# A change to a kernel

A Trainium2 kernel in raw Bass. Each change is traced through the code before it is run; then its result is given, and at the end why.

## The inputs

From the reference program:

~~~python
kernel_name = 'mk_xattn_ffn_d1_seqx_r4_41db5a'
~~~

The reference program's inputs, by name, type and shape:

~~~text
x: float32 [8, 256, 256]
ctx_1024: float32 [8, 120, 256]
mask_SxS2_bk1: bool [256, 120]
mask_BxS2_bf0: bool [8, 120]
L0_xattn_Wq: float32 [256, 256]
L0_xattn_bq: float32 [256]
L0_xattn_Wk: float32 [256, 256]
L0_xattn_bk: float32 [256]
L0_xattn_Wv: float32 [256, 256]
L0_xattn_bv: float32 [256]
L0_xattn_Wo: float32 [256, 256]
L0_xattn_bo: float32 [256]
L0_ffn_router_w: float32 [256, 8]
L0_ffn_router_b: float32 [8]
L0_ffn_expert_w: float32 [8, 256, 256]
L0_ffn_expert_b: float32 [8, 256]
~~~

## The kernel

This version passes the check below. Parts that the changes do not touch are left out, as marked.

~~~python
from contextlib import ExitStack
import concourse.bass as bass
from concourse import mybir
F32 = mybir.dt.float32
F32R = mybir.dt.float32r
BF16 = mybir.dt.bfloat16
U8 = mybir.dt.uint8
U32 = mybir.dt.uint32
I32 = mybir.dt.int32
ALU = mybir.AluOpType
ACT = mybir.ActivationFunctionType
AX_X = mybir.AxisListType.X
P = 128
BIG = float(2 ** 100)
EPS = 1e-5
def xattn_moe_kernel(nc, x, ctx_in, attn_mask, key_mask, Wq, Wk, Wv, Wo, bq_bk, bv, bo,
                     router_w, router_b, expert_w, expert_b, out):
    B, T, D = x.shape
    S = key_mask.shape[0] - 8
    E = router_w.shape[1]
# ... lines 21 to 23 left out
    KC = D // P
# ... lines 25 to 29 left out
    NT = B * TH
    M0 = 8
    SB = B - 2
    NS = SB * TH
    NB = NS + E - 1
    EP = E // 2
    NU = TH * EP
    HR = 8
    CW = D + 4
    C_RS, C_NB, C_GATE, C_ID = D, D + 1, D + 2, D + 3
    CAPR = P + NS * P
    U0 = CAPR // P
# ... lines 42 to 45 left out
    with es:
        def sb(name, shape, dt=F32):
            return es.enter_context(nc.sbuf_tensor(name, shape, dt))
# ... lines 49 to 54 left out
        ind8 = sb("ind8", [P, 8])
        ind = sb("ind", [P, 2])
        iota8 = sb("iota8", [P, E])
# ... lines 58 to 72 left out
        am8 = sb("am8", [P, T], U8)
        kp8 = sb("kp8", [P, B], U8)
        amf = sb("amf", [P, T], BF16)
        kpf = sb("kpf", [P, B])
        xr = sb("xr", [P, NT, CW])
# ... lines 78 to 95 left out
        tT = sb("tT", [P, B, KC, T], BF16)
# ... lines 97 to 116 left out
        utri = sb("utri", [P, P], BF16)
        onesb = sb("onesb", [P, P], BF16)
        tri8 = sb("tri8", [P, E, E])
        j128 = sb("j128", [P, E, NS])
        jblk = sb("jblk", [P, NB])
        jrow = sb("jrow", [P, NB])
        zer = sb("zer", [P, CW])
        oh = sb("oh", [P, NT, E], BF16)
        cum = sb("cum", [P, NS + 1, E], BF16)
        tot = sb("tot", [P, E])
        cmpn = sb("cmpn", [P, E, NS])
# ... lines 128 to 133 left out
        slot = sb("slot", [P, NS], U32)
        done = sb("done", [P, NB, E + 1])
        mine = sb("mine", [P, NB, E])
        place = sb("place", [P, NB, E])
        bef = sb("bef", [P, NB])
        be = sb("be", [P, NB], I32)
        ra = sb("ra", [P, NB], I32)
        hb = sb("hb", [P, HR, CW])
        hnb = sb("hnb", [P, 2, D])
        ob = e_nat[:, 0:HR, :]
# ... lines 144 to 149 stand in the diff
        mx8 = sb("mx8", [P, TH, 8])
        ix8 = sb("ix8", [P, TH, 8], U32)
        ixf = sb("ixf", [P, TH])
        lc = sb("lc", [P, TH, E])
# ... lines 154 to 156 left out
        dT = sb("dT", [E, T])
        ps = [es.enter_context(nc.psum_tensor(f"ps{i}", [P, 512], F32)) for i in range(8)]
        TR, PJ, OV = ps[0], ps[1], ps[7]
        MX = [ps[2], ps[3]]
        ST = [ps[4], ps[5]]
        RT = ps[6]
        RTk = RT[:, :].rearrange("p (k t) -> p k t", k=KC)
        TRk = TR[:, :].rearrange("p (k t) -> p k t", k=KC)
        PJk = PJ[:, :].rearrange("p (k t) -> p k t", k=KC)
        OVg = OV[:, :].rearrange("p (g t) -> p g t", g=2)
# ... lines 167 to 188 stand in the diff
        def unit(u):
            b, n = SB + u // NU, u % NU
            return b, n // TH, n % TH, UB[u]
        TURN = [MX[0][:, 0:D], MX[1][:, 0:D]]
        PROD = [ST[0][:, 0:D], ST[1][:, 0:D]]
# ... lines 194 to 196 left out
        def _(sp):
            def load(b):
                sp.dma_start(xr[:, tiles(b), 0:D], x[b].rearrange("(h p) d -> p h d", p=P)).then_inc(s(f"d_x{b}"), 16)
            load(0)
            sp.dma_start(ctxs[:, 0, :, :], ctx_in[:, 0, :, :]).then_inc(s("d_c0"), 16)
            sp.dma_start(bqk[:, :, :], bq_bk).then_inc(s("d_bqk"), 16)
            sp.dma_start(am8[:, :], attn_mask).then_inc(s("d_mk"), 16)
            sp.dma_start(kp8[:, :], key_mask).then_inc(s("d_mk"), 16)
            load(1)
            sp.dma_start(bv_b[:, :], bv.partition_broadcast(P)).then_inc(s("d_bias"), 16)
            sp.dma_start(bo_b[:, :], bo.partition_broadcast(P)).then_inc(s("d_bias"), 16)
            sp.dma_start(rb_b[:, :], router_b.partition_broadcast(P)).then_inc(s("d_bias"), 16)
            sp.dma_start(eb[:, :], expert_b).then_inc(s("d_bias"), 16)
            sp.dma_start(r_nat[:, :, :], router_w.rearrange("(k p) e -> p k e", p=P)).then_inc(s("d_bias"), 16)
# ... lines 211 to 215 left out
            sp.wait_ge(s("c_dve"), 2)
            sp.dma_start(rows_d.rearrange("(e r) d -> r e d", e=E)[0:P],
                         zer[:, :].unsqueeze(1).to_broadcast([P, E, CW])).then_inc(s("d_z"), 16)
            sp.wait_ge(s("g_e"), EP)
# ... lines 220 to 225 left out
            sp.wait_ge(s("g_e"), KC * EP)
            sp.wait_ge(s("v_be"), 2)
            sp.wait_ge(s("d_z"), 16)
            sp.wait_ge(s("d_sc"), 16 * NS)
            for j in range(NB):
                load_block(j)
            for t in range(NS, NT):
                sp.wait_ge(s("v_dn"), (t // TH - SB) * NU + (EP - 1) * TH + t % TH + 1)
                sp.dma_start(out[t // TH, (t % TH) * P:(t % TH + 1) * P, :], xr[:, t, 0:D]).then_inc(s("d_out"), 16)
            for i in range(HR):
                sp.wait_ge(s(f"d_o{i}"), 16 * len([j for j in range(NB) if j % HR == i]))
            sp.wait_ge(s("d_out"), 16 * (NT - NS))
        @block.gpsimd
        def _(pool):
            c = s("c_pool")
            pool.memset(identf[:, :], 0.0).then_inc(c, 1)
            pool.memset(identb[:, :], 0.0).then_inc(c, 1)
# ... lines 243 to 265 stand in the diff
            pool.affine_select(out=idm[:, :], in_=idm[:, :], compare_op=ALU.not_equal, fill=1.0,
# ... lines 267 to 283 stand in the diff
                    pool.wait_ge(s("v_xn"), b)
                pool.tensor_tensor(rs1[:, :], ve1[:, :], mhalf[:, :], ALU.pow).then_inc(s("g_r1"), 1)
            def add_bo(b):
                if b == 0:
                    pool.wait_ge(s("d_bias"), 16 * 5)
                pool.wait_ge(s("v_xn"), b + 1)
                pool.tensor_tensor(xr[:, tiles(b), 0:D], xr[:, tiles(b), 0:D], bo_b[:, :].unsqueeze(1).to_broadcast([P, TH, D]),
                                   ALU.add).then_inc(s("g_xbo"), 1)
            def rsqrt2(b):
                pool.wait_ge(s("v_ve2"), b + 1)
                pool.tensor_tensor(xr[:, tiles(b), C_RS], ve2[:, :], mhalf[:, :], ALU.pow).then_inc(s("g_r2"), 1)
            def scatter(b):
                if b == 0:
                    pool.wait_ge(s("d_z"), 16)
                pool.wait_ge(s("v_slot"), b + 1)
                for t in range(TH * b, TH * b + TH):
                    pool.indirect_dma_start(rows_d, bass.IndirectOffsetOnAxis(ap=slot[:, t:t + 1], axis=0),
                                            xr[:, t, :], None).then_inc(s("d_sc"), 16)
            def store_block(j):
                pool.wait_ge(s("v_by"), j + 1)
                pool.indirect_dma_start(out_rows, bass.IndirectOffsetOnAxis(
                    ap=hb[:, j % HR, C_ID:C_ID + 1].bitcast(U32), axis=0), ob[:, j % HR, :], None,
                    bounds_check=B * T - 1, oob_is_err=False).then_inc(s(f"d_o{j % HR}"), 16)
            def split_expert_bias():
                pool.wait_ge(s("d_eb"), 32)
                pool.wait_ge(s("g_e"), 4)
                pool.tensor_copy(ebp[0:1, :, :], ebn[0:1, :, :]).then_inc(s("g_eb"), 1)
                pool.wait_ge(s("g_eb"), 1)
                pool.tensor_copy(ebp[32:33, :, :], ebn[32:33, :, :]).then_inc(s("g_eb"), 1)
# ... lines 313 to 316 left out
            def split_experts(n):
                k, e0 = n // EP, 2 * (n % EP)
                pool.wait_ge(s("d_e"), 16 * (k + 1))
                pool.tensor_copy(eH[:, k, e0:e0 + 2, :], e_nat[:, e0:e0 + 2, :]).then_inc(s("g_eH"), 1)
                pool.wait_ge(s("g_eH"), n + 1)
                pool.tensor_tensor(eL[:, k, e0:e0 + 2, :], e_nat[:, e0:e0 + 2, :],
                                   eH[:, k, e0:e0 + 2, :].bitcast(F32), ALU.subtract).then_inc(s("g_e"), 1)
            def ctx_split(b):
                if b >= 3:
                    pool.wait_ge(s("p_v"), b - 2)
                pool.tensor_copy(cH[:, b % 3, :, :], ctxs[:, b, :, :]).then_inc(s("g_cH"), 1)
                pool.wait_ge(s("g_cH"), b)
                pool.tensor_tensor(cL[:, b % 3, :, :], ctxs[:, b, :, :], cH[:, b % 3, :, :].bitcast(F32),
                                   ALU.subtract).then_inc(s("g_cL"), 1)
            def mask_table(b):
                pool.tensor_scalar(tT[:, b, :, :], amf[:, :].unsqueeze(1).to_broadcast([P, KC, T]),
                                   kpf[:, b:b + 1], None, ALU.add).then_inc(s("g_tT"), 1)
            def keys_masked(b):
                pool.wait_ge(s("a_kH"), KC * (b + 1))
                if b >= 3:
                    pool.wait_ge(s("p_st"), 2 * NQ * (b - 2))
                both = ind[:, :].unsqueeze(2).to_broadcast([P, 2, S])
                for m in range(KC):
                    a = pool.tensor_tensor(kbH[:, b % 3, m, :, :],
                                           kH[:, m, :].bitcast(F32).unsqueeze(1).to_broadcast([P, 2, S]), both, ALU.mult)
                a.then_inc(s("g_kbH"), 1)
                pool.wait_ge(s("v_kL"), b + 1)
                for m in range(KC):
# ... lines 345 to 380 stand in the diff
                 B + 1: [[13, 14], [15, 16], [17], [18], [19], [20], [], []]}
        DENSE = {B + 1: [[], [], [0], [1], [2], [3], [4], [5]]}
        SUMS = {B + 1: [[], [], [], [0], [1], [2], [3], [4, 5]]}
        LOADS = {B: [[0, 1, 2], [3, 4], [5, 6], [7, 8], [9, 10], [11, 12], [13, 14], [15, 16]],
                 B + 1: [[17, 18], [], [], [], [], [], [], []]}
        def at(table, i, f):
            return table[i][f] if i in table else []
        def left(table, n):
            return range(max(sum(table[B + 1], [])) + 1, n)
# ... lines 390 to 392 left out
        RTb = RT[:, 0:KC * T // 2].bitcast(BF16).rearrange("p (c t) -> p c t", c=KC)
        @block.tensor
        def _(pe):
# ... lines 396 to 407 left out
            def a_keys(b):
                pe.wait_ge(s("v_cL") if b == 0 else s("g_cL"), max(b, 1))
                for m in range(KC):
                    t = three(PJ[:, m * S:(m + 1) * S],
                              (lambda k: wH[:, 1, k, m * P:(m + 1) * P], lambda k: wL[:, 1, k, m * P:(m + 1) * P]),
                              (lambda k: cH[:, b % 3, k, :], lambda k: cL[:, b % 3, k, :]))
                t.then_inc(s("p_k"), 1)
            def a_values(b):
                if b == 0:
                    pe.wait_ge(s("v_w"), 3)
                t = three(TR[0:S, 0:D], (lambda k: cH[:, b % 3, k, :], lambda k: cL[:, b % 3, k, :]),
                          (lambda k: wH[:, 2, k, :], lambda k: wL[:, 2, k, :]))
                t.then_inc(s("p_v"), 1)
            def a_x_turn(b):
                pe.wait_ge(s("v_xn"), b + 1)
                turn4(lambda h, k: xn[:, h, k * P:(k + 1) * P]).then_inc(s("p_xT"), 1)
            def a_queries(b):
                pe.wait_ge(s("v_xL"), b + 1)
                if b == 0:
                    pe.wait_ge(s("v_w"), 2)
                for m in range(KC):
                    t = three(PJk[:, m, :],
                              (lambda k: wH[:, 0, k, m * P:(m + 1) * P], lambda k: wL[:, 0, k, m * P:(m + 1) * P]),
                              (lambda k: xH[:, k, :], lambda k: xL[:, k, :]))
                t.then_inc(s("p_q"), 1)
            def mx(b, i):
# ... lines 434 to 440 stand in the diff
                    if n >= 1:
                        pe.wait_ge(s("v_mx"), 2 * n - 1 + rr)
                    pe.matmul(MX[rr][:, 0:G * S], tT[:, b, 0, h * P:(h + 1) * P],
                              idm[:, :].unsqueeze(1).to_broadcast([P, G, S]), start=True, stop=False)
                for c in range(KC):
                    for rr in range(2):
                        rows = tile_row(2 * rp + rr)
                        t = pe.matmul(MX[rr][:, c * 2 * S:(c + 1) * 2 * S], qH[rows, b % 3, c, h * P:(h + 1) * P],
                                      kbH[rows, b % 3, c, :, :], start=False, stop=(c == KC - 1))
                        if c == KC - 1:
                            t.then_inc(s("p_mx"), 1)
# ... lines 452 to 457 left out
            def st(b, g):
                n = NQ * b + g
                rp, e = g // 2, g % 2
                if g == 0:
                    pe.wait_ge(s("a_T"), b + 1)
                    pe.wait_ge(s("g_kbL"), b + 1)
                    pe.wait_ge(s("v_qL"), b + 1)
                for rr in range(2):
                    if n >= 1:
                        pe.wait_ge(s("a_exp"), 2 * n - 1 + rr)
# ... lines 468 to 476 left out
            def pv(b, g):
                n = NQ * b + g
                pe.wait_ge(s("a_exp"), 2 * n + 2)
                pe.wait_ge(s("v_va"), b + 1)
# ... lines 481 to 507 left out
            def c_hidden_turn(b):
                pe.wait_ge(s("a_hn"), b + 1)
                turn4(lambda h, k: hn[:, h, k * P:(k + 1) * P]).then_inc(s("p_hT"), 1)
            def c_logits(b):
# ... lines 512 to 514 left out
                if b > SB:
                    pe.wait_ge(s("v_acc"), b - SB)
# ... lines 517 to 532 left out
            def r_gates_turn(b):
                pe.wait_ge(s("v_dsp"), b - SB + 1)
                if b > SB:
                    pe.wait_ge(s("v_acc"), b - SB)
# ... lines 537 to 539 left out
            def r_bias(b):
                pe.wait_ge(s("a_dT"), b - SB + 1)
# ... lines 542 to 551 left out
            def block_step(j):
                if j < NB:
                    pe.wait_ge(s("a_hb"), j + 1)
                    if j == 0:
                        pe.wait_ge(s("v_mx"), 2 * NP * B)
# ... lines 557 to 561 left out
                if j >= 2:
# ... lines 563 to 565 left out
                    if m == 0:
                        pe.wait_ge(s("a_exp"), 2 * NQ * B)
                        pe.wait_ge(s("g_eb"), 3)
                        pe.wait_ge(s("g_e"), KC * EP)
# ... lines 570 to 578 left out
            def dense_unit(u):
                b, p, h, bank = unit(u)
                if u == 0:
                    pe.wait_ge(s("g_e"), KC * EP)
                if u % NU == 0:
                    pe.wait_ge(s("v_hL"), b + 1)
                if u == 0:
                    pe.wait_ge(s("a_ov"), 2 * B)
                if bank is PJ:
                    pe.wait_ge(s("v_x1"), B)
                if bank is TR:
                    pe.wait_ge(s("v_hL"), B)
                before = [w for w in range(u) if UB[w] is bank]
                if before:
                    pe.wait_ge(s("v_dn"), before[-1] + 1)
                hi, lo = hidden_buf(b)
                three(bank[:, :].rearrange("p (e d) -> p e d", e=2),
                      (lambda k: hi[:, k, h * P:(h + 1) * P], lambda k: lo[:, k, h * P:(h + 1) * P]),
                      (lambda k: eH[:, k, 2 * p:2 * p + 2, :], lambda k: eL[:, k, 2 * p:2 * p + 2, :])).then_inc(s("p_dn"), 1)
# ... lines 598 to 604 stand in the diff
                for f in range(NF):
# ... lines 606 to 620 stand in the diff
                        if isM:
                            mx(M, 0)
                        if isA:
# ... lines 624 to 629 stand in the diff
                            c_logits(R)
                    if f == 2:
                        if isC:
                            c_out_turn(C)
                        if isS:
                            st(i, 1)
                    if f == 3:
                        if isM:
                            mx(M, 1)
                        if isS:
                            pv(i, 0)
                        if isA:
                            read("v_va", A)
# ... lines 643 to 648 stand in the diff
                        if isC:
                            read("v_xL", A)
                            c_norm_turn(C)
                        if isA:
# ... lines 653 to 659 stand in the diff
                        if isC:
                            read("v_qL", A)
                            c_project(C)
                        if isR and R >= SB:
                            r_gates_turn(R)
                    if f == 6:
                        if isS:
                            st(i, 3)
                        if isR and R < SB:
# ... lines 669 to 674 stand in the diff
                        if isS:
                            pv(i, 2)
# ... lines 677 to 682 stand in the diff
                    for j in at(STEPS, i, f):
                        block_step(j)
            for j in left(STEPS, NB + 2):
# ... lines 686 to 689 left out
        def _(act):
            def block_part(j):
                if j < NB:
# ... lines 693 to 695 left out
                    act.activation(hnb[:, j % 2, :], hb[:, j % HR, 0:D], ACT.Identity, scale=hb[:, j % HR, C_RS:C_RS + 1],
                                   bias=hb[:, j % HR, C_NB:C_NB + 1]).then_inc(s("a_hb"), 1)
                if 1 <= j <= NB:
# ... lines 699 to 702 left out
                    act.activation(bH[:, m % 3, :, :], TURN[m % 2], ACT.Copy).then_inc(s("a_bH"), 1)
            def exp(b, g):
                n = NQ * b + g
                for rr in range(2):
# ... lines 707 to 709 left out
                    act.activation(pr[:, (2 * g + rr) % PR, :, :], ST[rr][0:S, :], ACT.Exp, scale=SCALE).then_inc(s("a_exp"), 1)
            def out_copy(b, half):
# ... lines 712 to 714 left out
                act.activation(ou[:, 2 * half:2 * half + 2, :], OVg, ACT.Copy).then_inc(s("a_ov"), 1)
            def keys_high(b):
                act.wait_ge(s("p_k"), b + 1)
                if b >= 1:
                    act.wait_ge(s("v_kL"), b)
                    act.wait_ge(s("g_kbH"), b)
                for m in range(KC):
                    act.activation(kH[:, m, :], PJ[:, m * S:(m + 1) * S], ACT.Identity,
                                   bias=bqk[:, 1, m:m + 1]).then_inc(s("a_kH"), 1)
            def x_high(b):
                act.wait_ge(s("p_xT"), b + 1)
                if b >= 1:
                    act.wait_ge(s("p_q"), b)
                act.activation(xH[:, :, :], TR[:, :], ACT.Copy).then_inc(s("a_xH"), 1)
            def queries_high(b):
                act.wait_ge(s("p_q"), b + 1)
                for m in range(KC):
                    act.activation(qH[:, b % 3, m, :], PJk[:, m, :], ACT.Identity,
                                   bias=bqk[:, 0, m:m + 1]).then_inc(s("a_qH"), 1)
            def gate_exp(b):
                act.wait_ge(s("v_lc"), b + 1)
                act.activation(le[:, :, :], lc[:, :, :], ACT.Exp).then_inc(s("a_le"), 1)
            def norm_high(b):
# ... lines 738 to 740 left out
                act.activation(oH[:, :, :], TR[:, :], ACT.Copy).then_inc(s("a_onH"), 1)
            def hidden_high(b):
# ... lines 743 to 745 left out
                act.activation(hidden_buf(b)[0][:, :, :], TR[:, :], ACT.Copy).then_inc(s("a_hH"), 1)
            def max_copy(b):
                act.wait_ge(s("p_T"), b + 1)
                act.activation(tT[0:M0, b, :, :], RTb[0:M0], ACT.Copy).then_inc(s("a_T"), 1)
            def hidden(b):
# ... lines 751 to 753 left out
                for h in range(TH):
                    t = TH * b + h
                    a = act.activation(hn[:, h, :], xr[:, t, 0:D], ACT.Identity, scale=xr[:, t, C_RS:C_RS + 1],
                                       bias=xr[:, t, C_NB:C_NB + 1])
                a.then_inc(s("a_hn"), 1)
# ... lines 759 to 764 stand in the diff
                act.activation(wH[:, i, :, :], w_nat[:, i, :, :], ACT.Copy).then_inc(s("a_w"), 1)
            act.dma_start(w_nat[:, 1, :, :], Wk).then_inc(s("d_w1"), 16)
            act.dma_start(w_nat[:, 0, :, :], Wq).then_inc(s("d_w0"), 16)
            act.dma_start(w_nat[:, 2, :, :], Wv).then_inc(s("d_w2"), 16)
            act.dma_start(ctxs[:, 1:B, :, :], ctx_in[:, 1:B, :, :]).then_inc(s("d_c1"), 16)
            act.dma_start(w_nat[:, 3, :, :], Wo).then_inc(s("d_w3"), 16)
            weight_high(0)
            act.wait_ge(s("d_c0"), 16)
            act.activation(cH[:, 0, :, :], ctxs[:, 0, :, :], ACT.Copy).then_inc(s("a_cH"), 1)
# ... lines 774 to 779 stand in the diff
                for f in range(NF):
# ... lines 781 to 790 stand in the diff
                        exp(i, 1)
                    if f == 3 and isA:
                        x_high(A)
                    if f == 4:
                        if isS:
                            exp(i, 2)
                        if isR:
                            gate_exp(R)
                        if isC:
                            norm_high(C)
                        if isA:
                            queries_high(A)
                    if f == 5:
                        if isS:
                            out_copy(i, 0)
                        if isR and R >= SB:
                            gates_copy(R)
# ... lines 808 to 815 stand in the diff
                        if isC:
                            hidden(C)
                    for j in at(STEPS, i, f):
                        block_part(j)
                if i == -1:
                    act.activation(rH[:, :, :], r_nat[:, :, :], ACT.Copy).then_inc(s("a_r"), 1)
            for j in left(STEPS, NB + 3):
                block_part(j)
        @block.vector
        def _(v):
            cnt = [0]
            def link(ins):
# ... lines 828 to 839 stand in the diff
                link(i)
                for h in range(TH):
                    i = v.bn_aggr(mvt[:, h, :], stt[:, h, :])
                link(i)
                v.tensor_scalar(vet[:, :], mvt[:, :, 1], EPS, None, ALU.add).then_inc(s(name), 1)
            def ln1_stats(b):
# ... lines 846 to 848 left out
                ln_stats(lambda h: xr[:, TH * b + h, 0:D], st1, mv1, ve1, "v_ve1")
            def ln1_apply(b):
                v.wait_ge(s("g_r1"), b + 1)
                if b >= 1:
                    v.wait_ge(s("p_xT"), b)
                for h in range(TH):
                    i = v.tensor_scalar(xn[:, h, :], xr[:, TH * b + h, 0:D], mv1[:, h, 0:1], rs1[:, h:h + 1],
                                        ALU.subtract, ALU.mult)
                i.then_inc(s("v_xn"), 1)
            def keys_low(bn):
                v.wait_ge(s("a_kH"), KC * (bn + 1))
                if bn >= 2:
                    v.wait_ge(s("g_kbL"), bn - 1)
                for m in range(KC):
                    i = v.scalar_tensor_tensor(out=kL[:, bn % 2, m, :], in0=PJ[:, m * S:(m + 1) * S],
                                               scalar=bqk[:, 1, m:m + 1], in1=kH[:, m, :].bitcast(F32),
                                               op0=ALU.add, op1=ALU.subtract)
                i.then_inc(s("v_kL"), 1)
            def values(bn):
                v.wait_ge(s("p_v"), bn + 1)
                if bn >= 3:
                    v.wait_ge(s("p_pv"), NQ * (bn - 2))
                v.tensor_tensor(va[:, bn % 3, :, 0, :], TR[0:S, 0:D].rearrange("p (h d) -> p h d", h=H),
                                bv_b[0:S, :].rearrange("p (h d) -> p h d", h=H), ALU.add).then_inc(s("v_va"), 1)
# ... lines 873 to 877 left out
            def x_low(bn):
                v.wait_ge(s("a_xH"), bn + 1)
                v.tensor_tensor(xL[:, :, :], TRk, xH[:, :, :].bitcast(F32), ALU.subtract).then_inc(s("v_xL"), 1)
            def queries_low(bn):
                pn = bn % 3
                v.wait_ge(s("a_qH"), KC * (bn + 1))
                if bn >= 3:
                    v.wait_ge(s("p_st"), 2 * NQ * (bn - 2))
                for m in range(KC):
                    i = v.scalar_tensor_tensor(out=qL[:, pn, m, :], in0=PJk[:, m, :], scalar=bqk[:, 0, m:m + 1],
                                               in1=qH[:, pn, m, :].bitcast(F32), op0=ALU.add, op1=ALU.subtract)
                i.then_inc(s("v_qL"), 1)
# ... lines 890 to 902 left out
            def route_choice(b):
# ... lines 904 to 913 left out
                v.wait_ge(s("a_le"), b + 1)
# ... lines 915 to 929 left out
            def blocks():
# ... lines 931 to 944 left out
                v.tensor_reduce(ra[:, :], place[:, :, :], AX_X, ALU.max).then_inc(s("v_be"), 1)
                link(v.tensor_reduce(bef[:, :], done[:, :, 1:E + 1], AX_X, ALU.add))
                v.tensor_scalar(be[:, :], bef[:, :], float(E - 1), None, ALU.min).then_inc(s("v_be"), 1)
            def maxima(b, i):
                h, rp = i // 2, i % 2
                if i == 0 and b >= 2:
                    v.wait_ge(s("p_T"), b - 1)
                for rr in range(2):
                    r = 2 * rp + rr
                    v.wait_ge(s("p_mx"), 2 * (NP * b + i) + rr + 1)
                    v.tensor_reduce(nm[:, b % 2, h, :, 2 * r:2 * r + 2],
                                    MX[rr][:, 0:G * S].rearrange("p (c e s) -> p c e s", c=KC, e=2),
                                    AX_X, ALU.max, negate=True).then_inc(s("v_mx"), 1)
            def normalise(b):
# ... lines 959 to 968 left out
                for h in range(TH):
                    v.tensor_tensor(on[:, h, :].rearrange("p (n d) -> p n d", n=H), o4[h][:, :, 0, :],
                                    rdn[:, h, :].unsqueeze(2).to_broadcast([P, H, DK]),
                                    ALU.mult).then_inc(s("v_on"), 1)
            def norm_low(b):
                v.wait_ge(s("a_onH"), b + 1)
                v.tensor_tensor(oL[:, :, :], TRk, oH[:, :, :].bitcast(F32), ALU.subtract).then_inc(s("v_onL"), 1)
            def residual(b):
                v.wait_ge(s("p_op"), b + 1)
                v.wait_ge(s("g_xbo"), b + 1)
                v.tensor_tensor(xr[:, tiles(b), 0:D], xr[:, tiles(b), 0:D], PJk, ALU.add).then_inc(s("v_x1"), 1)
                v.wait_ge(s("v_x1"), b + 1)
# ... lines 981 to 983 left out
            def hidden_offset(b):
                v.wait_ge(s("g_r2"), b + 1)
                v.scalar_tensor_tensor(out=xr[:, tiles(b), C_NB], in0=mv2[:, :, 0], scalar=-1.0,
                                       in1=xr[:, tiles(b), C_RS], op0=ALU.mult, op1=ALU.mult).then_inc(s("v_nb"), 1)
            def hidden_low(b):
                v.wait_ge(s("a_hH"), b + 1)
                hi, lo = hidden_buf(b)
                v.tensor_tensor(lo[:, :, :], TRk, hi[:, :, :].bitcast(F32), ALU.subtract).then_inc(s("v_hL"), 1)
            def block_part(j):
# ... lines 993 to 999 left out
                if j >= 3:
# ... lines 1001 to 1004 left out
                    v.scalar_tensor_tensor(out=ob[:, m % HR, :], in0=PROD[m % 2], scalar=hb[:, m % HR, C_GATE:C_GATE + 1],
                                           in1=hb[:, m % HR, 0:D], op0=ALU.mult, op1=ALU.add).then_inc(s("v_by"), 1)
            def dense_part(u):
                b, p, h, bank = unit(u)
                v.wait_ge(s("v_dsp"), b - SB + 1)
                v.wait_ge(s("p_dn"), u + 1)
                for e in range(2):
                    i = v.scalar_tensor_tensor(out=xr[:, TH * b + h, 0:D], in0=bank[:, e * D:(e + 1) * D],
                                               scalar=dsp[:, b % 2, h, 2 * p + e:2 * p + e + 1],
                                               in1=xr[:, TH * b + h, 0:D], op0=ALU.mult, op1=ALU.add)
                    if e == 0:
                        link(i)
                i.then_inc(s("v_dn"), 1)
                v.wait_ge(s("v_dn"), u + 1)
            def weight_low(n):
                i = ORDER[n]
                v.wait_ge(s("a_w"), n + 1)
                v.tensor_tensor(wL[:, i, :, :], w_nat[:, i, :, :], wH[:, i, :, :].bitcast(F32), ALU.subtract).then_inc(s("v_w"), 1)
            ln1_stats(0)
# ... lines 1024 to 1059 stand in the diff
                            route_logits(R)
                    if f == 4:
                        if isC:
                            norm_low(C)
# ... lines 1064 to 1075 stand in the diff
                        if isM:
                            maxima(M, 3)
                        if isR and R < SB:
                            slots(R)
                        if R == SB - 1:
                            blocks()
                    if f == 7:
                        if isR and R >= SB:
                            add_bias(R)
                            v.wait_ge(s("v_acc"), R - SB + 1)
                        if isC:
                            hidden_offset(C)
                        if isM:
                            empty_rows(M)
# ... lines 1090 to 1103 left out
def _layouts(np, inputs):
    i = {n.replace("L0_xattn_", "").replace("L0_ffn_", ""): np.asarray(a) for n, a in inputs.items()}
    D, H = i["Wq"].shape[0], 16
# ... lines 1107 to 1110 left out
    B, S = ctx.shape[1:]
# ... lines 1112 to 1138 left out
~~~

## The check

Each version is built for the chip and then run in the instruction-level simulator with its race detector on. The run must end, and the outputs must be finite and agree with the reference within bounds. A version can fail by a data race, a semaphore race, a deadlock, NaN or inf, wrong values, a read of memory that it has not written, or a refusal by the build. The simulator fills memory that was never written with NaN and refuses most reads of bytes that still belong to an earlier tile. The race detector takes semaphore waits and drains, with what follows from them, as order. Queue order serves between TensorE's matmuls and transposes, except in the row-tile case below; on another engine it does not order a compute instruction's write after an earlier compute instruction's read, whatever the distance. It also counts as data races, when nothing orders them, two engines on one PSUM bank and 32-partition quadrant, reads included; two matmuls from different row tiles of one tiling mode into one bank and quadrant; and two Pool instructions in which different Q7 cores both read or both write the same 16 partitions, the cores being counted from each operand's start partition. A wait on an engine's compute instruction covers its earlier compute instructions. Most reads of SBUF or PSUM bytes last written under another tensor's name are refused, padding included.

## Change 1, to the kernel above

~~~diff
--- before.py
+++ after.py
@@ -144,6 +144,7 @@
         ebn = sb("ebn", [33, E, D])
         ebp = sb("ebp", [33, E, D], F32R)
         oner = sb("oner", [33, P], F32R)
+        warm = sb("warm", [P, 512], BF16)
         bH = sb("bH", [P, 3, KC, P], F32R)
         bL = sb("bL", [P, 3, KC, P], F32R)
         lg = sb("lg", [P, TH, E])
@@ -167,22 +168,23 @@
         ORDER = (1, 0, 2, 3)
         def tile_row(r):
             return slice(32 * r, 32 * r + 32)
-        NCONST = 25
+        NCONST = 12
+        NLATE = 13
         S_ = {}
         def s(name):
             if name not in S_:
                 S_[name] = sem(name)
             return S_[name]
         for n in ("d_w0 d_w1 d_w2 d_w3 d_e d_bqk d_mk d_bias d_z d_c0 d_c1 d_out d_sc "
-                  "c_pool c_dve p_dn v_dn a_T a_dT a_w v_w g_eH g_e g_mk g_tT g_cH g_cL g_kbH g_kbL "
+                  "c_pool c_late c_warm c_dve p_dn v_dn a_T a_dT a_w v_w g_eH g_e g_mk g_tT g_cH g_cL g_kbH g_kbL "
                   "g_r1 g_r2 p_xT p_q p_k p_v p_st p_pv p_mx p_T p_ot p_on p_op p_hT p_lg p_dT p_bs "
-                  "a_xH a_qH a_cH a_kH a_exp a_onH a_hH a_hn a_le "
+                  "a_tT a_xH a_qH a_cH a_kH a_exp a_onH a_hH a_hn a_le "
                   "v_ve1 v_xn v_xL v_qL v_cL v_kL v_va v_mx v_on v_onL v_x1 v_ve2 v_nb v_hL v_lc v_oh v_dsp v_acc "
                   "a_ov g_xbo a_r v_r p_rk v_slot v_be d_eb g_eb a_hb p_bT a_bH v_bL p_by v_by "
                   "dve").split() + [f"d_x{b}" for b in range(B)] + [f"d_hb{i}" for i in range(HR)] + [f"d_o{i}" for i in range(HR)]:
             s(n)
         block = es.enter_context(nc.Block())
-        ITER = range(-2, B + 2)
+        ITER = range(-1, B + 2)
         def hidden_buf(b):
             return (xH, xL) if b == B - 1 else (hH, hL)
         UB = [(OV, PJ)[n % 2] for n in range(NU)] + [(OV, PJ, TR)[n % 3] for n in range(NU)]
@@ -243,23 +245,7 @@
             pool.memset(idm[:, :], 0.0).then_inc(c, 1)
             pool.memset(ind8[:, :], 1.0).then_inc(c, 1)
             pool.memset(mhalf[:, :], -0.5).then_inc(c, 1)
-            pool.iota(iota8[:, :], pattern=[[1, E]], base=0, channel_multiplier=0,
-                      allow_small_or_imprecise_dtypes=True).then_inc(c, 1)
-            pool.memset(utri[:, :], 1.0).then_inc(c, 1)
-            pool.memset(tri8[:, :, :], 1.0).then_inc(c, 1)
-            pool.memset(onesb[:, :], 1.0).then_inc(c, 1)
-            pool.iota(j128[:, :, :], pattern=[[CAPR, E], [P, NS]], base=P, channel_multiplier=0,
-                      allow_small_or_imprecise_dtypes=True).then_inc(c, 1)
-            pool.iota(jrow[:, :], pattern=[[P, NB]], base=0, channel_multiplier=0,
-                      allow_small_or_imprecise_dtypes=True).then_inc(c, 1)
-            pool.iota(cum[:, 0, :], pattern=[[U0, E]], base=1, channel_multiplier=0,
-                      allow_small_or_imprecise_dtypes=True).then_inc(c, 1)
-            pool.iota(xr[:, :, C_ID].bitcast(I32), pattern=[[P, NT]], base=0, channel_multiplier=1).then_inc(c, 1)
-            pool.memset(ebp[:, :, :].bitcast(F32), 0.0).then_inc(c, 1)
-            pool.memset(oner[:, :].bitcast(F32), 1.0).then_inc(c, 1)
-            pool.iota(jblk[:, :], pattern=[[1, NB]], base=0, channel_multiplier=0,
-                      allow_small_or_imprecise_dtypes=True).then_inc(c, 1)
-            pool.wait_ge(c, 16)
+            pool.wait_ge(c, 5)
             for m in (identf, identb):
                 pool.affine_select(out=m[:, :], in_=m[:, :], compare_op=ALU.not_equal, fill=1.0,
                                    base=0, pattern=[[-1, P]], channel_multiplier=1).then_inc(c, 1)
@@ -267,17 +253,36 @@
                                base=-M0, pattern=[[-1, S]], channel_multiplier=1).then_inc(c, 1)
             pool.affine_select(out=ind8[:, :], in_=ind8[:, :], compare_op=ALU.is_ge, fill=0.0,
                                base=0, pattern=[[-DK, 8]], channel_multiplier=1).then_inc(c, 1)
-            pool.wait_ge(c, 20)
+            pool.wait_ge(c, 9)
             pool.tensor_copy(sel[:, :, :], idm[:, :].unsqueeze(1).to_broadcast([P, M0, S])).then_inc(c, 1)
             pool.affine_select(out=ind8[:, :], in_=ind8[:, :], compare_op=ALU.is_ge, fill=0.0,
                                base=DK - 1, pattern=[[DK, 8]], channel_multiplier=-1).then_inc(c, 1)
-            pool.wait_ge(c, 21)
+            pool.wait_ge(c, 10)
             pool.affine_select(out=sel[:, :, :], in_=sel[:, :, :], compare_op=ALU.not_equal, fill=1.0,
                                base=0, pattern=[[-1, M0], [0, S]], channel_multiplier=1).then_inc(c, 1)
-            pool.affine_select(out=utri[:, :], in_=utri[:, :], compare_op=ALU.is_gt, fill=0.0,
-                               base=0, pattern=[[1, P]], channel_multiplier=-1).then_inc(c, 1)
-            pool.affine_select(out=tri8[:, :, :], in_=tri8[:, :, :], compare_op=ALU.is_gt, fill=0.0,
-                               base=0, pattern=[[1, E], [-1, E]], channel_multiplier=0).then_inc(c, 1)
+            def late_constants():
+                n = s("c_late")
+                pool.iota(iota8[:, :], pattern=[[1, E]], base=0, channel_multiplier=0,
+                          allow_small_or_imprecise_dtypes=True).then_inc(n, 1)
+                pool.memset(utri[:, :], 1.0).then_inc(n, 1)
+                pool.memset(tri8[:, :, :], 1.0).then_inc(n, 1)
+                pool.memset(onesb[:, :], 1.0).then_inc(n, 1)
+                pool.iota(j128[:, :, :], pattern=[[CAPR, E], [P, NS]], base=P, channel_multiplier=0,
+                          allow_small_or_imprecise_dtypes=True).then_inc(n, 1)
+                pool.iota(jrow[:, :], pattern=[[P, NB]], base=0, channel_multiplier=0,
+                          allow_small_or_imprecise_dtypes=True).then_inc(n, 1)
+                pool.iota(jblk[:, :], pattern=[[1, NB]], base=0, channel_multiplier=0,
+                          allow_small_or_imprecise_dtypes=True).then_inc(n, 1)
+                pool.iota(cum[:, 0, :], pattern=[[U0, E]], base=1, channel_multiplier=0,
+                          allow_small_or_imprecise_dtypes=True).then_inc(n, 1)
+                pool.iota(xr[:, :, C_ID].bitcast(I32), pattern=[[P, NT]], base=0, channel_multiplier=1).then_inc(n, 1)
+                pool.memset(oner[:, :].bitcast(F32), 1.0).then_inc(n, 1)
+                pool.memset(ebp[:, :, :].bitcast(F32), 0.0).then_inc(n, 1)
+                pool.wait_ge(n, NLATE - 2)
+                pool.affine_select(out=utri[:, :], in_=utri[:, :], compare_op=ALU.is_gt, fill=0.0,
+                                   base=0, pattern=[[1, P]], channel_multiplier=-1).then_inc(n, 1)
+                pool.affine_select(out=tri8[:, :, :], in_=tri8[:, :, :], compare_op=ALU.is_gt, fill=0.0,
+                                   base=0, pattern=[[1, E], [-1, E]], channel_multiplier=0).then_inc(n, 1)
             def rsqrt1(b):
                 pool.wait_ge(s("v_ve1"), b + 1)
                 if b >= 1:
@@ -345,36 +350,37 @@
                     a = pool.tensor_tensor(kbL[:, b % 3, m, :, :],
                                            kL[:, b % 2, m, :].unsqueeze(1).to_broadcast([P, 2, S]), both, ALU.mult)
                 a.then_inc(s("g_kbL"), 1)
+            rsqrt1(0)
             pool.wait_ge(s("c_dve"), 4)
-            pool.wait_ge(s("d_mk"), 32)
-            pool.tensor_scalar(amf[:, :], am8[:, :], -BIG, None, ALU.mult).then_inc(s("g_mk"), 1)
-            pool.tensor_scalar(kpf[:, :], kp8[:, :], -BIG, None, ALU.mult).then_inc(s("g_mk"), 1)
+            keys_masked(0)
+            pool.wait_ge(s("d_c1"), 16)
+            ctx_split(1)
             pool.wait_ge(s("g_mk"), 2)
-            mask_table(0)
+            mask_table(1)
+            add_bo(0)
             for i in ITER:
                 A, M, C = i + 2, i + 1, i - 1
                 if A < B:
                     rsqrt1(A)
                     keys_masked(A)
                     add_bo(A)
-                if i == -2:
-                    pool.wait_ge(s("d_c1"), 16)
-                    ctx_split(1)
-                if 0 <= i + 2 < B - 1:
+                if i + 2 < B - 1:
                     mask_table(i + 3)
-                    if i >= -1:
-                        ctx_split(i + 3)
+                    ctx_split(i + 3)
+                if i == -1:
+                    late_constants()
                 for n in {-1: [0, 1], 0: [2, 3], 1: [4], 2: [5], 3: [6], 4: [7]}.get(i, []):
                     split_experts(n)
                 if i == 0:
+                    pool.wait_ge(s("c_late"), NLATE)
                     split_expert_bias()
-                if 0 <= i - 2 < SB:
-                    scatter(i - 2)
                 if i == B:
                     for j in range(EARLY):
                         store_block(j)
                 if 0 <= C < B:
                     rsqrt2(C)
+                if 0 <= i - 2 < SB:
+                    scatter(i - 2)
             for j in range(EARLY, NB):
                 store_block(j)
         STEPS = {B: [[], [0], [1, 2], [3, 4], [5, 6], [7, 8], [9, 10], [11, 12]],
@@ -434,7 +440,7 @@
                 h, rp = i // 2, i % 2
                 if i == 0:
                     pe.wait_ge(s("g_kbH"), b + 1)
-                    pe.wait_ge(s("g_tT"), b + 1)
+                    pe.wait_ge(s("g_tT") if b else s("a_tT"), max(b, 1))
                     pe.wait_ge(s("a_qH"), KC * (b + 1))
                 n = NP * b + i
                 for rr in range(2):
@@ -598,7 +604,19 @@
             def read(name, b, per=1):
                 if 0 <= b < B:
                     pe.wait_ge(s(name), per * (b + 1))
+            def keep_warm(n):
+                for _ in range(n):
+                    pe.matmul(ST[0][:, :], warm[:, 0:P], warm[:, :], start=True, stop=True)
+            pe.wait_ge(s("c_warm"), 1)
+            keep_warm(18)
+            pe.wait_ge(s("v_w"), 1)
+            a_keys(0)
             pe.wait_ge(s("c_pool"), NCONST)
+            a_x_turn(0)
+            keep_warm(6)
+            read("v_kL", 0)
+            a_queries(0)
+            a_values(0)
             for i in ITER:
                 A, M, C, R = i + 2, i + 1, i - 1, i - 2
                 isA, isM, isS, isC, isR = (0 <= n < B for n in (A, M, i, C, R))
@@ -606,15 +624,13 @@
                     if f == 0:
                         if isC:
                             pv(C, 3)
+                        if isA:
+                            read("v_x1", R)
+                            read("v_qL", M)
+                            a_keys(A)
                         if isR:
                             read("v_onL", R)
                             c_hidden_turn(R)
-                        if isA:
-                            read("v_x1", R)
-                            read("v_qL", M)
-                            if i == -2:
-                                pe.wait_ge(s("v_w"), 1)
-                            a_keys(A)
                         if isS:
                             st(i, 0)
                     if f == 1:
@@ -624,6 +640,8 @@
                             read("v_hL", R)
                             read("v_xL", M)
                             a_values(A)
+                        if i == -1:
+                            keep_warm(2)
                         if isR:
                             if R == 0:
                                 pe.wait_ge(s("v_r"), 1)
@@ -643,6 +661,9 @@
                             if isC:
                                 pe.wait_ge(s("v_on"), TH * C + 1)
                             a_x_turn(A)
+                        if i == -1:
+                            mx(M, 2)
+                            keep_warm(3)
                     if f == 4:
                         if isS:
                             st(i, 2)
@@ -653,7 +674,7 @@
                             read("v_kL", A)
                             a_queries(A)
                     if f == 5:
-                        if isM:
+                        if isM and i >= 0:
                             mx(M, 2)
                         if isS:
                             pv(i, 1)
@@ -669,6 +690,8 @@
                             r_ranks(R)
                         if isM:
                             mx(M, 3)
+                        if i == -1:
+                            keep_warm(4)
                         if isR and R >= SB:
                             r_bias(R)
                     if f == 7:
@@ -677,6 +700,8 @@
                         if isM:
                             read("v_slot", R)
                             turn_max(M)
+                        if i == -1:
+                            keep_warm(3)
                     for u in at(DENSE, i, f):
                         dense_unit(u)
                     load_experts(at(LOADS, i, f))
@@ -759,6 +784,13 @@
             def gates_copy(b):
                 act.wait_ge(s("p_dT"), b - SB + 1)
                 act.activation(dT[:, :], RT[0:E, 0:T], ACT.Copy).then_inc(s("a_dT"), 1)
+            def masks():
+                act.wait_ge(s("d_mk"), 32)
+                act.activation(amf[:, :], am8[:, :], ACT.Copy, scale=-BIG).then_inc(s("g_mk"), 1)
+                act.activation(kpf[:, :], kp8[:, :], ACT.Copy, scale=-BIG).then_inc(s("g_mk"), 1)
+                act.wait_ge(s("g_mk"), 2)
+                act.activation(tT[:, 0, :, :], amf[:, :].unsqueeze(1).to_broadcast([P, KC, T]), ACT.Identity,
+                               bias=kpf[:, 0:1]).then_inc(s("a_tT"), 1)
             def weight_high(n):
                 i = ORDER[n]
                 act.wait_ge(s(f"d_w{i}"), 16)
@@ -774,6 +806,11 @@
             weight_high(1)
             weight_high(2)
             act.wait_ge(s("d_bqk"), 16)
+            keys_high(0)
+            x_high(0)
+            masks()
+            queries_high(0)
+            weight_high(3)
             for i in ITER:
                 A, M, C, R = i + 2, i + 1, i - 1, i - 2
                 isA, isM, isS, isC, isR = (0 <= n < B for n in (A, M, i, C, R))
@@ -781,10 +818,10 @@
                     if f == 0:
                         if isC:
                             out_copy(C, 1)
+                        if isA:
+                            keys_high(A)
                         if isR:
                             hidden_high(R)
-                        if isA:
-                            keys_high(A)
                         if isS:
                             exp(i, 0)
                     if f == 2 and isS:
@@ -808,8 +845,6 @@
                     if f == 6:
                         if isS:
                             exp(i, 3)
-                        if i == -2:
-                            weight_high(3)
                     if f == 7:
                         if isM:
                             max_copy(M)
@@ -828,12 +863,11 @@
                 cnt[0] += 1
                 ins.then_inc(s("dve"), 1)
                 v.wait_ge(s("dve"), cnt[0])
+            v.memset(warm[:, :], 1.0).then_inc(s("c_warm"), 1)
             v.memset(zer[:, 0:C_ID], 0.0)
             v.memset(zer[:, C_ID:CW].bitcast(U32), 2 * B * T).then_inc(s("c_dve"), 1)
             v.memset(va[:, :, :, 1, :], 1.0).then_inc(s("c_dve"), 1)
             v.memset(done[:, :, 0:1], 1.0).then_inc(s("c_dve"), 1)
-            v.wait_ge(s("c_pool"), NCONST)
-            v.tensor_reduce(ind[:, :], ind8[:, :].rearrange("p (r e) -> p e r", e=2), AX_X, ALU.add).then_inc(s("c_dve"), 1)
             def ln_stats(src, stt, mvt, vet, name):
                 for h in range(TH):
                     i = v.bn_stats(stt[:, h, :], src(h))
@@ -1024,36 +1058,43 @@
             weight_low(0)
             v.wait_ge(s("a_cH"), 1)
             v.tensor_tensor(cL[:, 0, :, :], ctxs[:, 0, :, :], cH[:, 0, :, :].bitcast(F32), ALU.subtract).then_inc(s("v_cL"), 1)
+            v.wait_ge(s("c_pool"), NCONST)
+            v.tensor_reduce(ind[:, :], ind8[:, :].rearrange("p (r e) -> p e r", e=2), AX_X, ALU.add).then_inc(s("c_dve"), 1)
+            ln1_apply(0)
             weight_low(1)
-            ln1_apply(0)
+            v.wait_ge(s("d_bqk"), 16)
+            keys_low(0)
+            x_low(0)
             weight_low(2)
-            v.wait_ge(s("d_bqk"), 16)
+            queries_low(0)
+            v.wait_ge(s("d_bias"), 16 * 5)
+            values(0)
             for i in ITER:
                 A, M, C, R = i + 2, i + 1, i - 1, i - 2
                 isA, isM, isS, isC, isR = (0 <= n < B for n in (A, M, i, C, R))
                 for f in range(NF):
                     if f == 0:
-                        if isA and A:
+                        if isA:
                             ln1_stats(A)
+                        if isA:
+                            keys_low(A)
                         if isR:
                             hidden_low(R)
-                        if isA:
-                            keys_low(A)
                     if f == 1:
                         if isM:
                             maxima(M, 0)
                         if isA:
-                            if A == 0:
-                                v.wait_ge(s("d_bias"), 16 * 5)
                             values(A)
                     if f == 2:
-                        if isA and A:
+                        if isA:
                             ln1_apply(A)
                         if isC:
                             normalise(C)
                     if f == 3:
                         if isM:
                             maxima(M, 1)
+                        if i == -1:
+                            maxima(M, 2)
                         if isA:
                             x_low(A)
                         if isR:
@@ -1064,12 +1105,14 @@
                         if isA:
                             queries_low(A)
                     if f == 5:
-                        if isM:
+                        if isM and i >= 0:
                             maxima(M, 2)
                         if isR:
+                            if R == 0:
+                                v.wait_ge(s("c_late"), NLATE)
                             route_choice(R)
                     if f == 6:
-                        if i == -2:
+                        if i == -1:
                             weight_low(3)
                         if isC:
                             residual(C)
~~~

### Trace

1. Hunks in order.
- `warm` [P, 512] BF16 added, 1 KiB per partition.
- `NCONST` 25 to 12, `NLATE = 13`; semaphores `c_late`, `c_warm`, `a_tT`; `ITER` starts at -1.
- Pool: eleven fills leave the prologue for `late_constants()`; the waits become 5, 9, 10.
- Pool prelude: `rsqrt1(0)`, `keys_masked(0)`, `ctx_split(1)`, `mask_table(1)`, `add_bo(0)`; the mask work goes to ACT; `scatter` follows `rsqrt2`.
- `mx` waits on `a_tT` for b = 0.
- PE: `keep_warm` on ST[0]; prelude for batch 0 through PJ and TR; the i = -2 trip is gone; `a_keys` goes ahead of `c_hidden_turn`; `mx(M, 2)` earlier at i = -1.
- ACT: `masks()`, a prelude for batch 0, `keys_high` first.
- DVE: `warm` memset, `ind` later, a prelude for batch 0, a `c_late` wait, `maxima(M, 2)` earlier.

2. Do the constant counts agree? On `c_pool`: five memsets make 5; two identity selects, `idm` and `ind8` make 9; the `sel` copy 10, the second `ind8` select 11, the `sel` select 12 = `NCONST`. On `c_late`: iota8, utri, tri8, onesb, j128, jrow, jblk, cum, xr, oner, ebp make 11 = `NLATE - 2`, and two selects give 13. Both hold.

3. Are the late constants read too soon? DVE waits `c_late` at R == 0 before `route_choice`, and `scatter` follows `v_slot`, later in that chain. Pool waits 13 before rewriting `ebp`, and the PE block path waits `g_eb` 3, which covers `oner`. Which constants `route_logits` reads at f = 3 is left out; its name and `lg`/`lc` outputs give no sign of `iota8`.

4. Does `c_dve` still reach 4? zer, va, done, then `ind` after `c_pool` 12: yes. Pool performs `rsqrt1(0)` before that wait, and DVE's `ln1_stats(0)` comes before `ind`, so no cycle. `mhalf` is one of the first five counted memsets.

5. Are the ACT masks legal and ordered? `amf` and `kpf` come from `am8` and `kp8` after `d_mk` 32; `act.wait_ge(s("g_mk"), 2)` precedes their use. Copy with a scale and Identity with a [P, 1] bias are ordinary activations. Pool waits `g_mk` 2 before `mask_table(1)`. `g_tT` is now 1 after batch 1, which matches `max(b, 1)`.

6. Does `keep_warm` collide on ST[0]? It runs only in the prelude and at i = -1, where `isS` is false, so no `exp` reads ST yet; the first `st` is at i = 0 behind it in the PE queue, where matmuls complete in order. `c_warm` covers the SBUF read. Nothing here conflicts.

7. Does the prelude deadlock? PE `a_keys(0)` needs `v_w` 1 and `v_cL` 1, both from DVE before its `c_pool` wait. ACT `keys_high(0)` then follows `p_k`. DVE `ln1_apply(0)` needs `g_r1` from Pool. `a_x_turn(0)` gives `p_xT`, `x_high`, `x_low`; `a_queries(0)` gives `p_q`, then `queries_high`, `queries_low`; `a_values(0)` gives `p_v` for `values(0)`. The trip at i = -1 also advances: `maxima(0, 1)` frees the bank for `mx(0, 2)`, and DVE runs `maxima(0, 2)` after it without needing anything past that matmul.

8. PJ in the prelude: keys are read by ACT and DVE; PE's `read("v_kL", 0)` covers both, since `keys_low` waits `a_kH`. Queries go into PJ next; `read("v_qL", M)` at i = -1 frees them before `a_keys(1)`. PJ is safe.

9. TR in the prelude: `a_x_turn(0)` writes it, ACT `x_high(0)` and DVE `x_low(0)` read it, and `a_queries(0)` waits `v_xL` 1 before `a_values(0)` overwrites TR[0:S, 0:D]. Safe up to there. The reader of that write is DVE `values(0)`, which reads `TR[0:S, 0:D]` and raises `v_va` to 1.

10. Which line frees TR from `values(0)` before the next PE write? Within the loop, the value read is guarded by `read("v_va", A)` at f = 3 before `a_x_turn(A)`. In the removed i = -2 trip the order was values, `v_va`, x turn, so `v_xL` for M sufficed before the next `a_values`. The prelude reverses this: x turn first, values last, with no `v_va` wait.

At i = -1, A = 1, M = 0, R = -3, C = -2:
- f = 0: `read("v_x1", -3)` does nothing; `read("v_qL", 0)` waits `v_qL` 1; `a_keys(1)` waits `g_cL` 1 and writes PJ.
- f = 1: `mx(0, 0)` waits `g_kbH` 1, `a_tT` 1, `a_qH` KC, with no `v_mx` wait as n = 0; `read("v_hL", -3)` does nothing; `read("v_xL", 0)` waits `v_xL` 1, already met; `a_values(1)` has a wait only for b == 0, and writes `TR[0:S, 0:D]`.

11. Could one of these waits cover `values(0)` indirectly? DVE order is `queries_low(0)` (`v_qL` 1), `d_bias` wait, `values(0)` (`v_va` 1). A wait on `v_qL` covers earlier DVE instructions, and `values(0)` is later. `x_low` and `weight_low(2)` are earlier too. Pool's `g_kbH` and `g_cL` come from `keys_masked(0)` and `ctx_split(1)`, whose printed waits are `c_dve`, `a_kH`, `v_kL`, `d_c1`, `g_cH`; ACT's `a_tT` and `a_qH` rest on `d_mk` and `p_q`. None follows `v_va`. The bodies of `three` and `turn4` are left out; nothing printed gives them a batch to wait for.

So the PE write of batch 1's values into bank 0 is unordered with the DVE read of batch 0's. Timing may separate them, by `a_keys(1)` and `mx(0, 0)`, but `values(0)` also stands behind the whole `d_bias` load. The Trainium skill's PSUM page says the chip does not arbitrate two engines on one bank and quadrant; it raises a collision, so a semaphore must keep them apart.

12. Remaining places. The `v_va` read at f = 3 waits 2, after the offending write. `a_keys` moved before `c_hidden_turn` touches PJ under `v_x1` and `v_qL`, while the turn touches TR; `a_values` still waits `v_hL`. `scatter` after `rsqrt2` adds no cycle: both wait DVE work that precedes them in program order. `ln1_stats(A)` keeps its linked form.

13. Weighing: counts, deadlock, masks and warm-up matmuls close. One fault stays open: TR is rewritten by `a_values(1)` with no wait that follows `values(0)`. The lack of order holds on every schedule, and the detector goes by waits, so a data race on bank 0 is forecast before any wrong value could be compared.

Verdict before the run: it fails with a data race (chance of passing: 7 in 100).

### Result

The version failed with a data race.

~~~text
PsumBankConflict: PSUM bank conflict (core 0): PE WRITE(ps0) and the earlier DVE READ(ps0) both use PSUM bank 0, partitions 0-31, and nothing orders them: the earlier instruction is DVE instruction #23 and engine PE is only synchronized with DVE instructions through #22.
Prior Instruction I-4073 : DVE TensorTensor wait:S[p_v]>=1 out=[dt.float32@va_set:[[1536, 120], [32, 16], [1, 16]]] in=[dt.float32@ps0_set:[[512, 120], [1, 256]], dt.float32@bv_b_set:[[256, 120], [1, 256]]] op=AluOpType.add  update:S[v_va]++1
Current Instruction I-811 :  PE Matmult wait:S[v_xL]>=1 out=[dt.float32@ps0_set:[[512, 120], [1, 256]]] in=[dt.float32r@wH_set+1024:[[2048, 128], [1, 256]], dt.float32r@cH_set+240:[[720, 128], [1, 120]]] start_tensor_calc=True stop_tensor_calc=False tile_size=(128, 128) tile_position=(0, 0) 
~~~

## Trying a fix

Step 10 found this fault: I-811 is the first matmul of `a_values(1)` writing ps0 (`TR`) after `v_xL` 1, and I-4073, DVE instruction #23, is `values(0)`. PE is synchronized only through #22. The repair supplies a wait for `v_va` 1 there.

~~~diff
--- before.py
+++ after.py
@@ -640,4 +640,5 @@
                             read("v_hL", R)
                             read("v_xL", M)
+                            read("v_va", M)
                             a_values(A)
                         if i == -1:
~~~

At i = -1 the new read waits for `v_va` 1, raised by `values(0)`, which needs only `p_v` 1 and the bias loads, so no cycle forms. In later trips the previous trip's `read("v_va", A)` already waited for the same count. `v_xL` stays, because in the loop it comes after the values. No space or count changes. The remaining risk is a second fault behind this one, perhaps in left-out readers of the late constants. Chance of passing: 85 in 100.

The patched version passed the check.

The run confirms that one PE wait on DVE's `v_va` is enough to pass the check; the patched version was not run on a chip. The patch cures the fault. It gives up only the chance that `a_values(1)` starts before `values(0)` has read TR, which was the race itself. From i = 0 on, the wait repeats a count already met at f = 3 of the trip before.

## Why change 1 failed

The rule is the check's: two engines on one PSUM bank and 32-partition quadrant need order, and a wait on an engine's compute instruction covers that instruction, that engine's earlier compute instructions, and what those instructions had themselves waited for. Before the change every batch ran values before the x turn, so `read("v_va", A)` ahead of `a_x_turn(A)` protected the read, and the next trip's wait on `v_xL` came later still. The prelude reversed that order for batch 0.

A chip is exposed too: the Trainium skill's PSUM page says the hardware does not arbitrate, and an overlap raises `PSUM_COLLISION` and mostly gives the reader wrong data. Whether the two overlap on a chip was not tried.

The trace in hindsight. The trace's forecast was right, and steps 10 and 11 decide it. The counts hold on recounting: 12 for `c_pool`, 11 + 2 = 13 for `c_late`, 4 for `c_dve`. Step 3 rests in part on a guess about the left-out `route_logits`, and step 11 on the left-out bodies of `three` and `turn4`. The patched version, which differs by the one `v_va` wait, settles the open doubts on `late_constants`, the ACT masks, `keep_warm` and deadlock for this check only. The trace named no second fault, and the run showed none.

To carry over. When a software pipeline's first trip is hand-unrolled in a new order, list for each shared PSUM bank the last reader on each engine in the prelude and check that the loop's first writer is ordered after it, for example by a wait on that reader's own semaphore, or on one raised by a later compute instruction of the same engine or by a compute instruction that had itself waited for the read. A wait on an earlier instruction of the same engine does not cover it.
